# Pacing of the indirect scatter and gather transfers on the GpSimd queue

A Trainium2 kernel in raw Bass, reviewed for correctness before it was run.

## The reference

~~~python
import numpy as np
import jax
import jax.numpy as jnp
def _softmax(x, axis=-1):
    return jax.nn.softmax(x, axis=axis)
def _gelu(x):
    return jax.nn.gelu(x, approximate=True)
def _silu(x):
    return jax.nn.silu(x)
def _sigmoid(x):
    return jax.nn.sigmoid(x)
def _layernorm(x, axis=-1, eps=1e-05):
    m = jnp.mean(x, axis=axis, keepdims=True)
    v = jnp.var(x, axis=axis, keepdims=True)
    return (x - m) / jnp.sqrt(v + eps)
def _scatter_add(tgt, idx, src, axis=0):
    return tgt.at[idx].add(src)
def _segment_sum(src, seg, n):
    return jax.ops.segment_sum(src, seg, n)
kernel_name = 'mk_seq_postln_d2_jaxref_r8_69c835'
def setup_inputs(seed: int=0):
    np.random.seed(seed)
    _w = jnp.asarray
    def _L0_attn_setup():
        import jax, jax.numpy as jnp
        import numpy as np
        import math
        D_MODEL = 256
        N_HEADS = 16
        D_HEAD = 128
        BATCH = 2
        SEQ = 256
        key = jax.random.key(seed)
        ks = jax.random.split(key, 5)
        std = 0.02
        x = jax.random.normal(ks[0], (BATCH, SEQ, D_MODEL), dtype=jnp.float32)
        W_Q = std * jax.random.normal(ks[1], (N_HEADS, D_HEAD, D_MODEL), dtype=jnp.float32)
        W_K = std * jax.random.normal(ks[2], (N_HEADS, D_HEAD, D_MODEL), dtype=jnp.float32)
        W_V = std * jax.random.normal(ks[3], (N_HEADS, D_HEAD, D_MODEL), dtype=jnp.float32)
        W_O = std * jax.random.normal(ks[4], (N_HEADS, D_MODEL, D_HEAD), dtype=jnp.float32)
        return {'x': x, 'W_Q': W_Q, 'W_K': W_K, 'W_V': W_V, 'W_O': W_O}
    _L0_attn_in = _L0_attn_setup()
    def _L0_ffn_setup():
        import jax, jax.numpy as jnp
        import numpy as np
        HID = 256
        N_EXP = 32
        F_EXP = 96
        TOP_K = 6
        F_SH = 192
        B, S = (1, 128)
        key = jax.random.key(seed)
        ks = jax.random.split(key, 8)
        s = 0.02
        return {'hidden_states': jax.random.normal(ks[0], (B, S, HID), dtype=jnp.float32), 'gate_w': jax.random.normal(ks[1], (HID, N_EXP), dtype=jnp.float32) * s, 'wg': jax.random.normal(ks[2], (N_EXP, HID, F_EXP), dtype=jnp.float32) * s, 'wu': jax.random.normal(ks[3], (N_EXP, HID, F_EXP), dtype=jnp.float32) * s, 'wd': jax.random.normal(ks[4], (N_EXP, F_EXP, HID), dtype=jnp.float32) * s, 'sg': jax.random.normal(ks[5], (HID, F_SH), dtype=jnp.float32) * s, 'su': jax.random.normal(ks[6], (HID, F_SH), dtype=jnp.float32) * s, 'sd': jax.random.normal(ks[7], (F_SH, HID), dtype=jnp.float32) * s}
    _L0_ffn_in = _L0_ffn_setup()
    def _L1_attn_setup():
        import jax, jax.numpy as jnp
        import numpy as np
        B_, S, H = (2, 256, 256)
        E = 2 * H
        P = 64
        NH = E // P
        N = 64
        G = 1
        K = 4
        CS = 32
        CONV_DIM = E + 2 * G * N
        PROJ = E + CONV_DIM + NH
        EPS = 1e-06
        def segment_sum(a):
            l = a.shape[-1]
            a_exp = jnp.broadcast_to(a[..., None], (*a.shape, l))
            a_exp = jnp.where(jnp.tril(jnp.ones((l, l), bool), -1), a_exp, 0.0)
            s = jnp.cumsum(a_exp, axis=-2)
            return jnp.where(jnp.tril(jnp.ones((l, l), bool), 0), s, -jnp.inf)
        key = jax.random.key(seed)
        ks = jax.random.split(key, 8)
        s = 0.02
        return {'x': jax.random.normal(ks[0], (B_, S, H), jnp.float32), 'in_proj_w': jax.random.normal(ks[1], (PROJ, H), jnp.float32) * s, 'conv_w': jax.random.normal(ks[2], (CONV_DIM, K), jnp.float32) * s, 'conv_b': jnp.zeros((CONV_DIM,), jnp.float32), 'dt_bias': jax.random.uniform(ks[3], (NH,), jnp.float32, 0.0, 1.0), 'A_log': jnp.log(jax.random.uniform(ks[4], (NH,), jnp.float32, 1.0, 16.0)), 'D': jnp.ones((NH,), jnp.float32), 'norm_w': jnp.ones((E,), jnp.float32), 'out_proj_w': jax.random.normal(ks[5], (H, E), jnp.float32) * s}
    _L1_attn_in = _L1_attn_setup()
    def _L1_ffn_setup():
        import jax, jax.numpy as jnp
        import numpy as np
        H = 256
        I = 176
        E = 16
        G = 4
        TOPK_GROUP = 2
        K = 4
        SI = 2 * I
        SCALE = 1.0
        NORM = True
        B, S = (4, 64)
        def _swiglu(h):
            g, u = jnp.split(h, 2, axis=-1)
            return jax.nn.silu(g) * u
        def _combine_weights(xt, gate_w):
            T = xt.shape[0]
            scores = jax.nn.softmax(xt @ gate_w.T, axis=-1)
            group_scores = scores.reshape(T, G, E // G).max(axis=-1)
            _, gidx = jax.lax.top_k(group_scores, TOPK_GROUP)
            gmask = jnp.zeros((T, G), bool).at[jnp.arange(T)[:, None], gidx].set(True)
            emask = jnp.repeat(gmask, E // G, axis=1)
            masked = jnp.where(emask, scores, 0.0)
            w, eidx = jax.lax.top_k(masked, K)
            if NORM:
                w = w / (w.sum(-1, keepdims=True) + 1e-20)
            w = w * SCALE
            return jnp.zeros((T, E), xt.dtype).at[jnp.arange(T)[:, None], eidx].add(w)
        key = jax.random.key(seed)
        ks = jax.random.split(key, 6)
        sc = lambda fan_in: 1.0 / np.sqrt(fan_in)
        return {'x': jax.random.normal(ks[0], (B, S, H), jnp.float32), 'gate_w': jax.random.normal(ks[1], (E, H), jnp.float32) * sc(H), 'expert_up_w': jax.random.normal(ks[2], (E, 2 * I, H), jnp.float32) * sc(H), 'expert_down_w': jax.random.normal(ks[3], (E, H, I), jnp.float32) * sc(I), 'shared_up_w': jax.random.normal(ks[4], (2 * SI, H), jnp.float32) * sc(H), 'shared_down_w': jax.random.normal(ks[5], (H, SI), jnp.float32) * sc(SI)}
    _L1_ffn_in = _L1_ffn_setup()
    _d = {'L0_attn_x': _L0_attn_in['x'], 'L0_attn_W_Q': _L0_attn_in['W_Q'], 'L0_attn_W_K': _L0_attn_in['W_K'], 'L0_attn_W_V': _L0_attn_in['W_V'], 'L0_attn_W_O': _L0_attn_in['W_O'], 'L0_ffn_gate_w': _L0_ffn_in['gate_w'], 'L0_ffn_wg': _L0_ffn_in['wg'], 'L0_ffn_wu': _L0_ffn_in['wu'], 'L0_ffn_wd': _L0_ffn_in['wd'], 'L0_ffn_sg': _L0_ffn_in['sg'], 'L0_ffn_su': _L0_ffn_in['su'], 'L0_ffn_sd': _L0_ffn_in['sd'], 'L1_attn_in_proj_w': _L1_attn_in['in_proj_w'], 'L1_attn_conv_w': _L1_attn_in['conv_w'], 'L1_attn_conv_b': _L1_attn_in['conv_b'], 'L1_attn_dt_bias': _L1_attn_in['dt_bias'], 'L1_attn_A_log': _L1_attn_in['A_log'], 'L1_attn_D': _L1_attn_in['D'], 'L1_attn_norm_w': _L1_attn_in['norm_w'], 'L1_attn_out_proj_w': _L1_attn_in['out_proj_w'], 'L1_ffn_gate_w': _L1_ffn_in['gate_w'], 'L1_ffn_expert_up_w': _L1_ffn_in['expert_up_w'], 'L1_ffn_expert_down_w': _L1_ffn_in['expert_down_w'], 'L1_ffn_shared_up_w': _L1_ffn_in['shared_up_w'], 'L1_ffn_shared_down_w': _L1_ffn_in['shared_down_w']}
    _x0 = _d['L0_attn_x']
    _d['L0_attn_x'] = jax.random.normal(jax.random.fold_in(jax.random.key(seed), 1), (8, 256, 256), dtype=_x0.dtype)
    del _x0
    return _d
def reference(L0_attn_x, L0_attn_W_Q, L0_attn_W_K, L0_attn_W_V, L0_attn_W_O, L0_ffn_gate_w, L0_ffn_wg, L0_ffn_wu, L0_ffn_wd, L0_ffn_sg, L0_ffn_su, L0_ffn_sd, L1_attn_in_proj_w, L1_attn_conv_w, L1_attn_conv_b, L1_attn_dt_bias, L1_attn_A_log, L1_attn_D, L1_attn_norm_w, L1_attn_out_proj_w, L1_ffn_gate_w, L1_ffn_expert_up_w, L1_ffn_expert_down_w, L1_ffn_shared_up_w, L1_ffn_shared_down_w):
    def _L0_attn_ref(x, W_Q, W_K, W_V, W_O):
        import jax, jax.numpy as jnp
        import numpy as np
        import math
        D_MODEL = 256
        N_HEADS = 16
        D_HEAD = 128
        BATCH = 2
        SEQ = 256
        d_head = W_Q.shape[1]
        seq_len = x.shape[1]
        scale = 1.0 / math.sqrt(d_head)
        q = jnp.einsum('bsd,hed->bhse', x, W_Q)
        k = jnp.einsum('bsd,hed->bhse', x, W_K)
        v = jnp.einsum('bsd,hed->bhse', x, W_V)
        scores = jnp.einsum('bhse,bhme->bhsm', q, k) * scale
        causal = jnp.triu(jnp.ones((seq_len, seq_len), dtype=bool), k=1)
        scores = jnp.where(causal, jnp.float32(-1000000000.0), scores)
        pattern = jax.nn.softmax(scores, axis=-1)
        z = jnp.einsum('bhsm,bhme->bhse', pattern, v)
        out = jnp.einsum('bhse,hde->bsd', z, W_O)
        return out
    def _L0_ffn_ref(hidden_states, gate_w, wg, wu, wd, sg, su, sd):
        import jax, jax.numpy as jnp
        import numpy as np
        HID = 256
        N_EXP = 32
        F_EXP = 96
        TOP_K = 6
        F_SH = 192
        B, S = (1, 128)
        orig_shape = hidden_states.shape
        x = hidden_states.reshape(-1, HID)
        scores = jax.nn.sigmoid(x @ gate_w)
        topk_w, topk_i = jax.lax.top_k(scores, TOP_K)
        topk_w = topk_w / (jnp.sum(topk_w, axis=-1, keepdims=True) + 1e-20)
        combine = jnp.sum(jax.nn.one_hot(topk_i, N_EXP, dtype=topk_w.dtype) * topk_w[..., None], axis=1)
        g = jnp.einsum('td,edf->tef', x, wg)
        u = jnp.einsum('td,edf->tef', x, wu)
        act = jax.nn.silu(g) * u
        routed = jnp.einsum('tef,efd,te->td', act, wd, combine)
        routed = routed.reshape(orig_shape)
        shared = jax.nn.silu(hidden_states @ sg) * (hidden_states @ su) @ sd
        return routed + shared
    def _L1_attn_ref(x, in_proj_w, conv_w, conv_b, dt_bias, A_log, D, norm_w, out_proj_w):
        import jax, jax.numpy as jnp
        import numpy as np
        B_, S, H = (2, 256, 256)
        E = 2 * H
        P = 64
        NH = E // P
        N = 64
        G = 1
        K = 4
        CS = 32
        CONV_DIM = E + 2 * G * N
        PROJ = E + CONV_DIM + NH
        EPS = 1e-06
        def segment_sum(a):
            l = a.shape[-1]
            a_exp = jnp.broadcast_to(a[..., None], (*a.shape, l))
            a_exp = jnp.where(jnp.tril(jnp.ones((l, l), bool), -1), a_exp, 0.0)
            s = jnp.cumsum(a_exp, axis=-2)
            return jnp.where(jnp.tril(jnp.ones((l, l), bool), 0), s, -jnp.inf)
        b, s, _ = x.shape
        proj = x @ in_proj_w.T
        gate, hBC, dt = jnp.split(proj, [E, E + CONV_DIM], axis=-1)
        xp = jnp.pad(hBC, ((0, 0), (K - 1, 0), (0, 0)))
        conv = sum((xp[:, k:k + s, :] * conv_w[:, k] for k in range(K))) + conv_b
        hBC = jax.nn.silu(conv)
        h, Bm, Cm = jnp.split(hBC, [E, E + G * N], axis=-1)
        dt = jax.nn.softplus(dt + dt_bias)
        A = -jnp.exp(A_log)
        h = h.reshape(b, s, NH, P)
        Bm = jnp.tile(Bm.reshape(b, s, G, N), (1, 1, NH // G, 1))
        Cm = jnp.tile(Cm.reshape(b, s, G, N), (1, 1, NH // G, 1))
        pad = -s % CS
        D_res = D[:, None] * jnp.pad(h, ((0, 0), (0, pad), (0, 0), (0, 0)))
        h = h * dt[..., None]
        A_d = A * dt
        def chunk(t):
            t = jnp.pad(t, ((0, 0), (0, pad)) + ((0, 0),) * (t.ndim - 2))
            return t.reshape(b, -1, CS, *t.shape[2:])
        hc, Ac, Bc, Cc = (chunk(h), chunk(A_d), chunk(Bm), chunk(Cm))
        Ac = jnp.transpose(Ac, (0, 3, 1, 2))
        A_cs = jnp.cumsum(Ac, axis=-1)
        L = jnp.exp(segment_sum(Ac))
        Gm = jnp.einsum('bclhn,bcshn->bclsh', Cc, Bc)
        M = Gm * jnp.transpose(L, (0, 2, 3, 4, 1))
        Y_diag = jnp.einsum('bclsh,bcshp->bclhp', M, hc)
        decay = jnp.exp(A_cs[..., -1:] - A_cs)
        Bdec = Bc * jnp.transpose(decay, (0, 2, 3, 1))[..., None]
        states = jnp.einsum('bclhn,bclhp->bchpn', Bdec, hc)
        states = jnp.concatenate([jnp.zeros_like(states[:, :1]), states], axis=1)
        A_last = jnp.pad(A_cs[..., -1], ((0, 0), (0, 0), (1, 0)))
        dchunk = jnp.transpose(jnp.exp(segment_sum(A_last)), (0, 3, 2, 1))
        new_states = jnp.einsum('bzjh,bzhpn->bjhpn', dchunk, states)
        states = new_states[:, :-1]
        sdo = jnp.exp(A_cs)
        Y_off = jnp.einsum('bclhn,bchpn->bclhp', Cc, states) * jnp.transpose(sdo, (0, 2, 3, 1))[..., None]
        y = (Y_diag + Y_off).reshape(b, -1, NH, P) + D_res
        y = y[:, :s].reshape(b, s, E)
        yf = y * jax.nn.silu(gate)
        var = jnp.mean(yf * yf, axis=-1, keepdims=True)
        yn = norm_w * (yf * jax.lax.rsqrt(var + EPS))
        return yn @ out_proj_w.T
    def _L1_ffn_ref(x, gate_w, expert_up_w, expert_down_w, shared_up_w, shared_down_w):
        import jax, jax.numpy as jnp
        import numpy as np
        H = 256
        I = 176
        E = 16
        G = 4
        TOPK_GROUP = 2
        K = 4
        SI = 2 * I
        SCALE = 1.0
        NORM = True
        B, S = (4, 64)
        def _swiglu(h):
            g, u = jnp.split(h, 2, axis=-1)
            return jax.nn.silu(g) * u
        def _combine_weights(xt, gate_w):
            T = xt.shape[0]
            scores = jax.nn.softmax(xt @ gate_w.T, axis=-1)
            group_scores = scores.reshape(T, G, E // G).max(axis=-1)
            _, gidx = jax.lax.top_k(group_scores, TOPK_GROUP)
            gmask = jnp.zeros((T, G), bool).at[jnp.arange(T)[:, None], gidx].set(True)
            emask = jnp.repeat(gmask, E // G, axis=1)
            masked = jnp.where(emask, scores, 0.0)
            w, eidx = jax.lax.top_k(masked, K)
            if NORM:
                w = w / (w.sum(-1, keepdims=True) + 1e-20)
            w = w * SCALE
            return jnp.zeros((T, E), xt.dtype).at[jnp.arange(T)[:, None], eidx].add(w)
        Bq, Sq, _ = x.shape
        xt = x.reshape(-1, H)
        cw = _combine_weights(xt, gate_w)
        out = jnp.zeros_like(xt)
        for e in range(E):
            a = _swiglu(xt @ expert_up_w[e].T)
            out = out + cw[:, e:e + 1] * (a @ expert_down_w[e].T)
        out = out + _swiglu(xt @ shared_up_w.T) @ shared_down_w.T
        return out.reshape(Bq, Sq, H)
    x = L0_attn_x
    x = _layernorm(x + _L0_attn_ref(x, L0_attn_W_Q, L0_attn_W_K, L0_attn_W_V, L0_attn_W_O), axis=-1)
    x = _layernorm(x + _L0_ffn_ref(x, L0_ffn_gate_w, L0_ffn_wg, L0_ffn_wu, L0_ffn_wd, L0_ffn_sg, L0_ffn_su, L0_ffn_sd), axis=-1)
    x = _layernorm(x + _L1_attn_ref(x, L1_attn_in_proj_w, L1_attn_conv_w, L1_attn_conv_b, L1_attn_dt_bias, L1_attn_A_log, L1_attn_D, L1_attn_norm_w, L1_attn_out_proj_w), axis=-1)
    x = _layernorm(x + _L1_ffn_ref(x, L1_ffn_gate_w, L1_ffn_expert_up_w, L1_ffn_expert_down_w, L1_ffn_shared_up_w, L1_ffn_shared_down_w), axis=-1)
    return x
_drawn_inputs = setup_inputs
def setup_inputs(seed=0):
    import zlib
    import numpy as np
    out = dict(_drawn_inputs(seed))
    spreads = {'L1_attn_conv_b': (0.0, 0.1), 'L1_attn_D': (1.0, 0.2), 'L1_attn_norm_w': (1.0, 0.2)}
    factors = {'L0_attn_W_Q': 4.271,
     'L0_attn_W_K': 4.769,
     'L0_ffn_gate_w': 4.82,
     'L0_ffn_wg': 3.934,
     'L0_ffn_wu': 4.467,
     'L0_ffn_wd': 4.152,
     'L1_attn_dt_bias': 5.722,
     'L1_attn_A_log': 8.0}
    for name, (base, spread) in spreads.items():
        noise = np.random.default_rng([zlib.crc32(name.encode()), seed]).standard_normal(out[name].shape)
        drawn = base * np.exp(spread * noise) if base else spread * noise
        out[name] = jnp.asarray(drawn.astype(out[name].dtype))
    for name, factor in factors.items():
        out[name] = (out[name] * factor).astype(out[name].dtype)
    return out
~~~

## The kernel before

This version passed the check below.

Parts that the change does not touch are left out, as marked.

~~~python
from contextlib import ExitStack
import concourse.bass as bass
from concourse import mybir
F32 = mybir.dt.float32
F32R = mybir.dt.float32r
I32 = mybir.dt.int32
ALU = mybir.AluOpType
ACT = mybir.ActivationFunctionType
AX = mybir.AxisListType
P = 128
BATCH, SEQ, D = 8, 256, 256
T = BATCH * SEQ
TILES = T // P
DC = D // P
BANK = 512
LN_EPS = 1e-5
QUAD = 4
QUADS = TILES // QUAD
HEADS, DH = 16, 128
HG = 2
GROUPS = HEADS // HG
PAIRS = BATCH // 2
UNITS = PAIRS * HG * 2
JOBS = 2 * HG + 2
WQ, WK, WV, WO = 0, HG * DC * DH, 2 * HG * DC * DH, 3 * HG * DC * DH
WA = 3 * HG * DC * DH + HG * D
MASKED = -1e9 * DH ** 0.5
SCALE = DH ** -0.5
SEL = 40
OUT = -1e30
SENTINEL = -2e30
TAKEN = -3e30
HALF = P // 2
SLOT = 32
HALVES = 2
HALF_TILES = TILES // HALVES
HALF_T = T // HALVES
BLOCK = 128
BLOCK_BITS = 7
REGION = HALF_T
REGION_BITS = 10
L0 = dict(layer=0, experts=32, width=96, top=6, up=2 * 96)
L1 = dict(layer=1, experts=16, width=176, top=4, groups=4, top_groups=2, up=3 * P)
LAYERS = L0, L1
SHARED = 2
def most_blocks(f):
    return (HALF_T * f["top"] + f["experts"] * (BLOCK - 1)) // BLOCK
for _f in LAYERS:
    _f["blocks"] = most_blocks(_f)
    _f["spare"] = _f["blocks"] - HALF_T * _f["top"] // BLOCK
    _f["last_row"] = _f["experts"] * REGION + (_f["spare"] - 1) * BLOCK
    _f["down"] = DC * _f["up"]
    _f["cols"] = _f["down"] + (2 if _f["width"] > P else 1) * D
ZERO_ROWS = 1792
ZEROED = 6
XS_ROWS = ZERO_ROWS * ZEROED * (GROUPS - 1) // HALVES
assert max(f["last_row"] for f in LAYERS) + BLOCK <= XS_ROWS
E, NH, HP, NS, TAPS = 512, 8, 64, 64, 4
EJ = E // P
CJ = EJ + 1
PT = 2 * SEQ
SSM_EPS = 1e-6
ROW = 3 * P
IN_JOBS = 10
# ... lines 65 to 68 left out
STREAM = shared_blocks(L0, range(TILES))
FIRST = {}
for _f, _h in ((L0, 0), (L0, 1), (L1, 0), (L1, 1)):
    if (_f, _h) == (L1, 0):
        FIRST["shared", 0] = len(STREAM)
        STREAM += shared_blocks(L1, range(HALF_TILES))
    FIRST[_f["layer"], _h] = len(STREAM)
    STREAM += routed_blocks(_f, _h)
FIRST["shared", 1] = len(STREAM)
STREAM += shared_blocks(L1, range(HALF_TILES, TILES))
BLOCKS = len(STREAM)
LAST = {(f["layer"], h): n for n, (f, h, _, _) in enumerate(STREAM)}
SHARED_AT = {(f["layer"], t): n for n, (f, h, t, s) in enumerate(STREAM) if h is None and s == 0}
def is_routed(n):
    return STREAM[n][1] is not None
def gives_output(n):
    return is_routed(n) or STREAM[n][3] == SHARED - 1
ROUTED = [n for n in range(BLOCKS) if is_routed(n)]
ROUTED_OF = {n: r for r, n in enumerate(ROUTED)}
OUTPUTS = [0]
for _n in range(BLOCKS):
    OUTPUTS.append(OUTPUTS[-1] + gives_output(_n))
L0_ROUTED = HALVES * L0["blocks"]
XB_RING, OUT_RING = 4, 4
L1_RING = 4
L0_RING = 2 * L1_RING
def out_place(n):
    f, h, m, _ = STREAM[n]
    before = sum(-(-STREAM[FIRST[k]][0]["blocks"] // 2) for k in ((0, 0), (0, 1), (1, 0), (1, 1)) if FIRST[k] < FIRST[f["layer"], h])
    return before + m // 2, m % 2
def ring_of(r):
# ... lines 100 to 102 left out
    k = r % L1_RING
    return k, len(range(k, L0_ROUTED, L0_RING)) + r // L1_RING
def gathered(f, t):
    return sum(LAYERS[i]["top"] for i in range(2) for u in range(TILES)
               if (i, u) <= (f["layer"], t) and (i * TILES + u) % 2 == (f["layer"] * TILES + t) % 2)
FRONT = 30, 62
MARKS = (((0, FIRST[0, 1]), (27, FIRST[0, 1] + 28), (110, FIRST["shared", 0] - 18), (128, FIRST["shared", 0])),
         ((0, FIRST["shared", 0]), (27, FIRST["shared", 0] + 24), (110, FIRST[1, 1] - 18), (128, FIRST[1, 1] - 4)))
SLOTS_AT = {}
for _h in range(HALVES):
    for (_v, _n), (_w, _m) in zip(MARKS[_h], MARKS[_h][1:]):
        for _s in range(_v, _w):
            SLOTS_AT.setdefault(_n + (_s - _v) * (_m - _n) // (_w - _v), []).append((_h, _s))
def slots_at(n):
    return SLOTS_AT.get(n, ())
GATHERED = tuple(6 * j for j in range(HALF_TILES))
COMBINED = tuple((6 * j + 7, 6 * j + 8) for j in range(HALF_TILES))
SCATTERED = tuple(range(48, 60, 2)) + tuple(range(60, 70)), tuple(range(48, 64))
TAIL = FIRST[1, 1]
def tail_mix(j):
    return TAIL + 8 + 5 * j if j < HALF_TILES else FIRST["shared", 1] + (6, 9, 12, 15)[j - HALF_TILES]
def load_at(n):
    f, h, m, _ = STREAM[n]
    first = FIRST[f["layer"], h]
    if f is L0:
        weights = first - 5 if h == 0 and m < L0_RING - 1 else n - 6
    else:
        weights = first - 5 if h == 0 and m < L1_RING else n - 3
    return weights, max(n - 6, first - 4 + m // 2)
LOADS = {}
for _n in ROUTED:
    for _kind, _at in zip(("weights", "rows"), load_at(_n)):
        LOADS.setdefault(_at, []).append((_kind, _n))
def weigh_at(f, q):
    return FIRST[0, 0] + 4 + 4 * q if f is L0 else TAIL + (1, 4, 10, 15)[q]
TURNED = {12: [(0, 0)], 13: [(0, 1)], 14: [(1, 0)], 15: [(1, 1)], 18: [(2, 0)], 19: [(2, 1)]}
def program(nc, x_rows, x_cols, attn_w, l0_gate, l1_gate, l0_w, l1_w, l0_shared, l1_shared, in_w_rows, ssm_cols, out_w, out):
    with ExitStack() as ctx:
        def sem(name):
            return ctx.enter_context(nc.semaphore(name))
        def dram(name, shape):
            return nc.dram_tensor(name, shape, F32, kind="Internal").ap()
# ... lines 145 to 165 left out
        causal = keep("causal", [P, 2 * P])
        x = keep("x", [P, TILES, D])
        xT = nc.alloc_sbuf_tensor_at("xT", [P, DC, T], F32, offset=keep.at)
        xT_hi = keep("xT_hi", [P, DC, T], F32R)
        acc = nc.alloc_sbuf_tensor_at("acc", [P, TILES, D], F32, offset=keep.at)
        xT_lo = keep("xT_lo", [P, DC, T], F32R)
        stats = keep("stats", [P, TILES, 6])
        mv = keep("mv", [P, TILES, 2])
        var, rstd, rtmp = (keep(n, [P, TILES]) for n in ("var", "rstd", "rtmp"))
        psum = ctx.enter_context(nc.psum_tensor("psum", [P, 8, BANK], F32))
        x_loaded = sem("x_loaded")
# ... lines 177 to 203 left out
        S_BANK, PT_BANK, Z_BANK, O_BANK, QKV_BANK = 0, 2, 3, 4, 6
# ... lines 205 to 221 left out
        in_w = res("in_w", [P, IN_JOBS, DC, P])
        shared_w = [res(f"l{i}_shared_w", [P, SHARED, f["cols"]]) for i, f in enumerate(LAYERS)]
        ow = res("ow", [P, EJ, D])
        dt = nc.alloc_sbuf_tensor_at("dt", [NH, PT], F32, offset=res.at)
        zeros = res("zeros", [P, 1, BANK])
        gate_w = [res(f"l{i}_gate_w", [P, DC * f["experts"]]) for i, f in enumerate(LAYERS)]
        cols = res("cols", [P, CJ * (TAPS + 1) + 2 * EJ + 2])
        ones, before = res("ones", [P, P]), res("before", [P, P])
        region_start = [res(f"l{i}_region_start", [P, SLOT]) for i in range(2)]
        block_no, block_row = res("block_no", [P, 1]), res("block_row", [P, 1])
        logit, weight = (res(n, [P, QUAD, SLOT]) for n in ("logit", "weight"))
        choices = [res("l0_choice", [P, TILES, SEL]), res("l1_choice", [P, QUAD, 24])]
        chosen = res("chosen", [P, QUAD, SEL])
        top8, group_top8 = res("top8", [P, QUAD, 8]), res("group_top8", [P, QUAD, 8])
        group_choice, group_chosen = res("group_choice", [P, QUAD, 16]), res("group_chosen", [P, QUAD, 16])
        row_stat = res("row_stat", [P, QUAD])
        prefix = res("prefix", [P, HALVES * (HALF_TILES + 1), SLOT])
        mask, place, score = (res(n, [P, TILES, SLOT]) for n in ("mask", "place", "score"))
        places = res("places", [P, TILES, 8])
        row_of = res("row_of", [P, TILES, 8], I32)
        back_of = [res(f"l{i}_back_of", [P, TILES, 8], I32) for i in range(2)]
        mix_of = [res(f"l{i}_mix_of", [P, TILES, 8]) for i in range(2)]
        count_i, blocks_i = res("count_i", [P, SLOT], I32), res("blocks_i", [P, SLOT], I32)
        blocks_f, blocks_sum, jump = (res(n, [P, SLOT]) for n in ("blocks_f", "blocks_sum", "jump"))
# ... lines 246 to 254 left out
        MIX_RING, DECAY_RING, MIXES = 2, 2, 3
# ... lines 256 to 260 left out
        b_out = low("b_out", [P, OUT_RING, D])
        og = low("og", [P, MIX_RING, L0["top"], D])
        start_row = low("start_row", [P, 2, 3, P])
        conv = low("conv", [P, CJ, PT])
        rows = low("rows", [NH, 2, ROW])
        neg_abs = rows[:].rearrange("h b c -> h (b c)")[:, 0:PT]
        h_tok = low("h_tok", [P, 4, E])
        decay_all = low("decay_all", [P, DECAY_RING, 2 * ROW])
        hits = nc.alloc_sbuf_tensor_at("hits", [P, QUAD * L0["top"] * SLOT], F32, offset=low.at)
        silu_gate, square, square_sum = (low(n, [P, PT]) for n in ("silu_gate", "square", "square_sum"))
        gram = low("gram", [P, 2, ROW])
# ... lines 272 to 274 left out
        expert_w = l0_w, l1_w
        xs = [dram(f"xs{h}", [XS_ROWS, D]) for h in range(HALVES)]
        os = [[dram(f"l{i}_os{h}", [f["blocks"] * BLOCK, D]) for h in range(HALVES)] for i, f in enumerate(LAYERS)]
        decay_dram = dram("decay_dram", [PAIRS, NH, 2 * ROW])
        small_loaded, xs_zeroed, tables_set = sem("small_loaded"), sem("xs_zeroed"), sem("tables_set")
# ... lines 280 to 285 left out
        counted, count_read, rows_summed, rows_turned, rows_known, weighed = (
            sem(n) for n in ("counted", "count_read", "rows_summed", "rows_turned", "rows_known", "weighed"))
        scattered = [sem(f"scattered{q}") for q in range(QUADS)]
        xb_loaded = [sem(f"xb_loaded{i}") for i in range(XB_RING)]
        bw_loaded = [sem(f"bw_loaded{i}") for i in range(L0_RING)]
        b_stored = [sem(f"b_stored{i}") for i in range(2)]
        xb_turned, xbT_ready, gu_ready, b_gated_ready, bt_ready = (sem(n) for n in ("xb_turned", "xbT_ready", "gu_ready", "b_gated_ready", "bt_ready"))
        b_down_done, b_copied = sem("b_down_done"), sem("b_copied")
        og_loaded = [sem(f"og_loaded{i}") for i in range(MIX_RING)]
        combined = sem("combined")
        start_ready, a_exp, a_ready, ow_scaled = (sem(n) for n in ("start_ready", "a_exp", "a_ready", "ow_scaled"))
# ... lines 297 to 305 left out
        TURN_BANK, GU_BANK, DOWN_BANK = 0, 1, 3
        A_BANK, B_BANK, C_BANK, D_BANK = 4, 5, 6, 7
        RANK_AT, COUNT_AT, ROWS_AT = P, 2 * P, 2 * P + SLOT
        LAST_OUT = GROUPS * 2 * PAIRS
# ... lines 310 to 314 left out
        JOB_DT, JOB_BC, JOB_H, JOB_G = 0, 1, 2, 6
        CONV_OF = {JOB_BC: EJ, **{JOB_H + j: j for j in range(EJ)}}
        def chain(out_ap, pairs, start=True, stop=True, **kw):
            for n, (w, m) in enumerate(pairs):
                last = nc.tensor.matmul(out_ap, w, m, start=start and n == 0, stop=stop and n == len(pairs) - 1, **kw)
            return last
        def per_row(t):
# ... lines 322 to 348 left out
        def _(sp):
            def next_group(g):
# ... lines 351 to 353 left out
                else:
                    sp.dma_start(aw_raw[:], attn_w[bass.ds(g + 1, 1)].rearrange("a p n -> p (a n)")).then_inc(aw_loaded, 16)
                for k in range(ZEROED):
                    n = ZEROED // HALVES * g + k // HALVES
                    by_part = xs[k % HALVES].rearrange("(n p r) d -> n p (r d)", p=P, r=ZERO_ROWS // P)
                    dst = by_part[n] if isinstance(n, int) else by_part[bass.ds(n, 1)].rearrange("a p w -> p (a w)")
                    sp.dma_start(dst.rearrange("p (a w) -> p a w", w=BANK), zeros[:].to_broadcast([P, ZERO_ROWS // P * D // BANK, BANK])) \
                        .then_inc(xs_zeroed, 16)
# ... lines 362 to 366 left out
            sp.dma_start(x[:], x_rows.rearrange("(i p) d -> p i d", p=P)).then_inc(x_loaded, 16)
            for i, g in enumerate((l0_gate, l1_gate)):
                sp.dma_start(gate_w[i][:], g.rearrange("p c e -> p (c e)")).then_inc(small_loaded, 16)
            sp.dma_start(cols[:], ssm_cols).then_inc(small_loaded, 16)
            for i, w in enumerate((l0_shared, l1_shared)):
                sp.dma_start(shared_w[i][:], w).then_inc(small_loaded, 16)
            sp.dma_start(in_w[:], in_w_rows).then_inc(small_loaded, 16)
# ... lines 374 to 380 left out
            def first_row_of(n):
                f, h, m, _ = STREAM[n]
                key = f["layer"], h, m // 8
                if key not in rows_of:
                    if m == 0:
                        sp.wait_ge(rows_known, HALVES * f["layer"] + h + 1)
                    while len(rows_of) > 1:
                        del rows_of[next(iter(rows_of))]
                    a = m // 8 * 8
                    _, rows_of[key] = nc.values_load_multi_w_load_instructions(
                        rows_at[f["layer"]][h][0:1, a:a + 8], engines=[mybir.EngineType.SP], min_val=0, max_val=f["last_row"],
                        skip_runtime_bounds_check_because="a sum over all experts of rows that exist, whoever chose what")
                return rows_of[key][m % 8]
            def weights_load(n):
# ... lines 395 to 403 left out
                sp.dma_start(bw[:, k * f["cols"]:(k + 1) * f["cols"]],
                             expert_w[f["layer"]][bass.ds(row >> REGION_BITS, 1)].rearrange("a p w -> p (a w)")).then_inc(bw_loaded[k], 16)
            def rows_load(n):
                f, h, m, _ = STREAM[n]
                r = ROUTED_OF[n]
                row = first_row_of(n)
                if m == 0:
                    for q in (2 * h, 2 * h + 1):
                        sp.wait_ge(scattered[q], 16 * QUAD * (L0["top"] + f["layer"] * L1["top"]))
                wait(sp, xb_turned, r - XB_RING + 1)
                sp.dma_start(xb[:, r % XB_RING, :], xs[h][bass.ds(row, BLOCK)]).then_inc(xb_loaded[r % XB_RING], 16)
            def block_store(n):
                f, h, m, _ = STREAM[n]
# ... lines 417 to 420 left out
                sp.wait_ge(b_copied, OUTPUTS[n + 1])
                sp.dma_start(os[f["layer"]][h][a * BLOCK:(m + 1) * BLOCK].rearrange("(i p) d -> p i d", p=P),
                             b_out[:, 2 * (pair % 2):2 * (pair % 2) + i + 1, :]).then_inc(b_stored[pair % 2], 16)
            def later_move(p):
                sp.wait_ge(conv_ready, CJ * p + 1)
                sp.dma_start(later[:], conv[NS:2 * NS, EJ, :]).then_inc(later_moved, 16)
            def rows_store(p):
                sp.wait_ge(rows_ready, p + 1)
                sp.dma_start(decay_dram[p], rows[:].rearrange("h b c -> h (b c)")).then_inc(rows_stored, 16)
            def decay_load(p, hd):
                g = p * NH + hd
# ... lines 432 to 440 left out
            for n in range(BLOCKS + 1):
                for kind, b in LOADS.get(n, ()):
                    if kind == "rows":
                        rows_load(b)
                for kind, b in LOADS.get(n, ()):
# ... lines 446 to 457 left out
                            if o == 9 + (2 * hd if hd >= DECAY_RING else 0):
                                decay_load(p, hd)
                for q in range(2):
                    if n == tail_mix(QUAD * q + 3) + 5:
                        store(q)
            for q in range(2, QUADS):
                store(q)
            sp.wait_ge(stored, 16 * QUADS)
        @block.gpsimd
        def _(pool):
            pool.memset(ident[:], 0.0).then_inc(const_ready, 1)
            pool.memset(causal[:], 0.0).then_inc(const_ready, 1)
            pool.wait_ge(const_ready, 2)
            pool.affine_select(out=ident[:], in_=ident[:], compare_op=ALU.not_equal, fill=1.0, base=0,
                               pattern=[[-1, P]], channel_multiplier=1).then_inc(const_ready, 1)
            pool.affine_select(out=causal[:, P:2 * P], in_=causal[:, P:2 * P], compare_op=ALU.is_ge, fill=MASKED,
                               base=0, pattern=[[-1, P]], channel_multiplier=1).then_inc(const_ready, 1)
            pool.memset(zeros[:], 0.0).then_inc(const_ready, 1)
            def low_part(g, part):
                pool.wait_ge(aw_hi_done, 4 * g + part + 1)
                w = slice(part * WK, (part + 1) * WK)
                pool.tensor_tensor(aw_lo[:, w], aw_raw[:, w], aw_hi[:, w].bitcast(F32), ALU.subtract).then_inc(aw_split, 1)
            def group(g):
                low_part(g, 3)
                for part in range(3):
                    low_part(g + 1, part)
            for part in range(3):
                low_part(0, part)
            for i in range(2):
                pool.memset(choices[i][:], SENTINEL).then_inc(tables_set, 1)
            pool.memset(group_choice[:], SENTINEL).then_inc(tables_set, 1)
            pool.memset(prefix[:], 0.0).then_inc(tables_set, 1)
            pool.memset(ones[:], 1.0).then_inc(tables_set, 1)
            pool.wait_ge(tables_set, 5)
            pool.affine_select(out=before[:], in_=ones[:], compare_op=ALU.is_gt, fill=0.0, base=0,
                               pattern=[[1, P]], channel_multiplier=-1).then_inc(tables_set, 1)
            for i in range(2):
                pool.iota(region_start[i][:], pattern=[[REGION, SLOT]], base=1, channel_multiplier=0,
                          allow_small_or_imprecise_dtypes=True).then_inc(tables_set, 1)
            pool.iota(block_no[:], pattern=[[0, 1]], base=0, channel_multiplier=1, allow_small_or_imprecise_dtypes=True).then_inc(tables_set, 1)
            pool.iota(block_row[:], pattern=[[0, 1]], base=0, channel_multiplier=BLOCK, allow_small_or_imprecise_dtypes=True).then_inc(tables_set, 1)
            group(0)
            with pool.Fori(1, GROUPS - 1) as g:
                group(g)
            low_part(GROUPS - 1, 3)
            def scatter(f, q, part=None):
                if part in (None, 0):
                    if f["layer"] == 0 and q == 0:
                        pool.wait_ge(xs_zeroed, 16 * ZEROED * (GROUPS - 1))
                    pool.wait_ge(placed, QUADS * f["layer"] + q + 1)
                rows = [(t, k) for t in range(QUAD * q, QUAD * (q + 1)) for k in range(f["top"])]
                for t, k in rows if part is None else rows[part:part + 1]:
                    pool.indirect_dma_start(xs[q // 2], bass.IndirectOffsetOnAxis(ap=row_of[:, t, k:k + 1], axis=0), x[:, t, :], None) \
                        .then_inc(scattered[q], 16)
            def all_stored(f, h):
                pairs = out_place(LAST[f["layer"], h])[0] + 1
                for i in range(2):
                    pool.wait_ge(b_stored[i], 16 * len(range(i, pairs, 2)))
                pool.wait_ge(weighed, QUADS * f["layer"] + 2 * h + 2)
            def gather(f, t, ks):
                i = f["layer"] * TILES + t
                if ks[0] == 0:
                    wait(pool, combined, i - MIX_RING + 1)
                for k in ks:
                    pool.indirect_dma_start(og[:, i % MIX_RING, k, :], None, os[f["layer"]][t // HALF_TILES],
                                            bass.IndirectOffsetOnAxis(ap=back_of[f["layer"]][:, t, k:k + 1], axis=0)).then_inc(og_loaded[i % MIX_RING], 16)
            def ssm_constants():
                pool.wait_ge(o_added, LAST_OUT)
                for b in range(2):
                    pool.memset(start_row[:, b, 1, :], 0.0)
                    for i in (0, 2):
                        pool.tensor_copy(start_row[:, b, i, :], ident[:])
                pool.memset(ones_col[:], 1.0).then_inc(start_ready, 1)
            def mixes(p, hd):
                g = NH * p + hd
                pool.wait_ge(since_ready, g + 1)
                pool.wait_ge(gram_copied, 2 * p + 2)
                pool.tensor_tensor(mix[:, g % MIXES], mix[:, g % MIXES], gram[:], ALU.mult).then_inc(mix_ready, 1)
            def square_add(p, j):
                pool.wait_ge(square_ready, EJ * p + j + 1)
                pool.tensor_tensor(square_sum[:], square_sum[:], square[:], ALU.add).then_inc(square_added, 1)
            for q in range(QUADS):
                scatter(L0, q)
                if q == 1:
                    ssm_constants()
            for n in range(FIRST[0, 1], BLOCKS):
                for h, v in slots_at(n):
                    if v == 0:
                        all_stored(L0, h)
                    for j in range(HALF_TILES):
                        k = v - GATHERED[j]
                        if 0 <= k < L0["top"]:
                            gather(L0, HALF_TILES * h + j, (k,))
                    for i in range(2):
                        p, o = 2 * h + i, v - FRONT[i]
                        for hd in range(NH):
                            if o == 13 + 2 * hd:
                                mixes(p, hd)
                        for j in range(1, EJ):
                            if o == 20 + 4 * j:
                                square_add(p, j)
                        if o in SCATTERED[i]:
                            scatter(L1, p, SCATTERED[i].index(o))
                if n == tail_mix(0) - 3:
                    all_stored(L1, 0)
                for j in range(HALF_TILES):
                    if n == tail_mix(j) - 3:
                        gather(L1, j, range(L1["top"]))
            all_stored(L1, 1)
            for t in range(HALF_TILES, TILES):
                gather(L1, t, range(L1["top"]))
        @block.scalar
        def _(act):
            def tokens_high(q):
                act.wait_ge(xT_loaded[q], 16)
                act.activation(xT_hi[:, :, q * BANK:(q + 1) * BANK], xT_raw[:, :, q * BANK:(q + 1) * BANK],
                               ACT.Copy).then_inc(xT_hi_ready, 1)
            def high_part(g, part):
                if part == 0:
                    act.wait_ge(aw_loaded, 16 * g + 16)
                w = slice(part * WK, (part + 1) * WK)
                act.activation(aw_hi[:, w], aw_raw[:, w], ACT.Copy).then_inc(aw_hi_done, 1)
            def qkv_high(g, bp, j):
# ... lines 581 to 593 left out
            def group(g, next_group, norm):
                for i, jobs, more_jobs, u_s, u_t, u_v, u_o in attn_schedule(next_group):
# ... lines 596 to 598 left out
                    if 10 <= i < 13 and next_group:
                        act.wait_ge(qkv_ready, (g + 1) * (PAIRS * JOBS) - (3, 2, 0)[i - 10])
                        high_part(g + 1, i - 10)
                    if u_s is not None:
                        u = u_s
                        act.wait_ge(s_masked, g * UNITS + u + 1)
# ... lines 605 to 610 left out
                    for bp, j in jobs:
                        qkv_high(g, bp, j)
                    if u_t is not None:
                        u = u_t
                        act.wait_ge(pT_ready, g * UNITS + u + 1)
                        act.activation(pT_last[:, u % 2, :], psum[:, PT_BANK, 2 * P:3 * P], ACT.Copy)
                        act.activation(pT_hi[:, u % 2, :], psum[:, PT_BANK, 0:2 * P], ACT.Copy).then_inc(pT_hi_ready, 1)
                    if u_v is not None:
                        u = u_v
                        act.wait_ge(z_ready, g * UNITS + u + 1)
# ... lines 621 to 628 left out
            tokens_high(0)
            for part in range(3):
                high_part(0, part)
            for j in range(JOBS):
                qkv_high(0, 0, j)
# ... lines 634 to 679 left out
            def step_decays(p):
                act.wait_ge(dt_ready, p + 1)
                act.wait_ge(a_ready, 1)
                steps = dt[:].rearrange("h (b t) -> h b t", b=2)
                act.activation(rows[:, :, 0:SEQ], steps, ACT.Exp, scale=a_col[0:NH, :])
                act.activation(rows[:, :, SEQ:ROW], steps[:, :, P:SEQ], ACT.Exp, scale=a_col[0:NH, :]).then_inc(decay_ready, 1)
            def conv_start(p, k):
                i = CONV_OF[k]
# ... lines 688 to 755 left out
        def _(dve):
            steps = [0]
            def chained(ins):
                steps[0] += 1
                ins.then_inc(dve_step, 1)
                dve.wait_ge(dve_step, steps[0])
            def inverse_root(root, value, tmp):
                chained(dve.tensor_scalar(root.bitcast(I32), value.bitcast(I32), 1, None, ALU.logical_shift_right))
                chained(dve.tensor_scalar(root.bitcast(I32), root.bitcast(I32), -1, 0x5f3759df, ALU.mult, ALU.add))
                for _ in range(3):
                    chained(dve.tensor_tensor(tmp, root, root, ALU.mult))
                    chained(dve.scalar_tensor_tensor(tmp, tmp, -0.5, value, ALU.mult, ALU.mult))
                    chained(dve.scalar_tensor_tensor(root, tmp, 1.5, root, ALU.add, ALU.mult))
            def tokens_low(q):
# ... lines 770 to 832 left out
            def choose(f, q):
                e, top, wide = f["experts"], f["top"], f["experts"] + 8
                choice = choices[0][:, QUAD * q:QUAD * (q + 1), :] if f["layer"] == 0 else choices[1][:]
                for i in range(QUAD):
                    last = dve.max(top8[:, i, :], choice[:, i, :])
                chained(last)
                chained(dve.memset(top8[:, :, top:8], SENTINEL))
                for i in range(QUAD):
                    last = dve.match_replace(chosen[:, i, 0:wide], top8[:, i, :], choice[:, i, 0:wide], TAKEN)
                chained(last)
                chained(dve.tensor_scalar(by_expert(mask, f)[:, QUAD * q:QUAD * (q + 1), :], chosen[:, :, 0:e], TAKEN, None, ALU.is_equal))
                for t in range(QUAD * q, QUAD * (q + 1)):
                    u = t + t // HALF_TILES
                    ins = dve.tensor_tensor(prefix[:, u + 1, 0:e], prefix[:, u, 0:e], mask[:, t, 0:e], ALU.add)
                    if t < QUAD * (q + 1) - 1:
# ... lines 848 to 850 left out
            def slots(f, q):
                gi, e, top = QUADS * f["layer"] + q, f["experts"], f["top"]
                tiles = slice(QUAD * q, QUAD * (q + 1))
                of = by_expert(place, f)[:, tiles, :]
# ... lines 855 to 861 left out
                chained(last)
                dve.tensor_scalar(row_of[:, tiles, 0:top], places[:, tiles, 0:top], -1.0, None, ALU.add).then_inc(placed, 1)
            def table(f, h):
                e, k = slice(0, f["experts"]), HALVES * f["layer"] + h
# ... lines 866 to 897 left out
            def rows_back(f, q):
                e, top, h = f["experts"], f["top"], q // 2
                tiles = slice(QUAD * q, QUAD * (q + 1))
                of = by_expert(place, f)[:, tiles, :]
# ... lines 902 to 906 left out
                chained(last)
                dve.tensor_scalar(back_of[f["layer"]][:, tiles, 0:top], places[:, tiles, 0:top], -1.0, None, ALU.add)
            def weights_of(f, q):
                e, top = f["experts"], f["top"]
                tiles = slice(QUAD * q, QUAD * (q + 1))
                wn = weight[:, :, 0:e]
                hit = hits[:, 0:QUAD * top * e].rearrange("p (i k e) -> p i k e", k=top, e=e)
                for i in range(QUAD):
                    t = QUAD * q + i
                    last = dve.tensor_tensor(hit[:, i], place[:, t, 0:e].rearrange("p (a e) -> p a e", a=1).to_broadcast([P, top, e]),
                                             per_row(places[:, t, 0:top]).to_broadcast([P, top, e]), ALU.is_equal)
                chained(last)
                for i in range(QUAD):
                    last = dve.tensor_tensor(hit[:, i], hit[:, i], wn[:, i, :].rearrange("p (a e) -> p a e", a=1).to_broadcast([P, top, e]), ALU.mult)
                chained(last)
                dve.tensor_reduce(mix_of[f["layer"]][:, tiles, 0:top], hit, AX.X, ALU.add).then_inc(weighed, 1)
                dve.wait_ge(weighed, QUADS * f["layer"] + q + 1)
            def combine(f, t, ks):
                i = f["layer"] * TILES + t
                if ks[0] == 0:
                    dve.wait_ge(b_copied, OUTPUTS[SHARED_AT[f["layer"], t] + SHARED])
                    chained(dve.tensor_tensor(x[:, t, :], x[:, t, :], acc[:, t, :], ALU.add))
                    dve.wait_ge(og_loaded[i % MIX_RING], 16 * gathered(f, t))
                for k in ks:
                    ins = dve.scalar_tensor_tensor(x[:, t, :], og[:, i % MIX_RING, k, :], mix_of[f["layer"]][:, t, k:k + 1], x[:, t, :], ALU.mult, ALU.add)
                    if k < f["top"] - 1:
                        chained(ins)
                if ks[-1] == f["top"] - 1:
                    ins.then_inc(combined, 1)
                    dve.wait_ge(combined, i + 1)
# ... lines 937 to 947 left out
            def group(g, next_group, norm):
                for i, jobs, more_jobs, u_s, u_t, u_v, u_o in attn_schedule(next_group):
                    if u_s is not None:
                        u = u_s
                        if u >= 2:
# ... lines 953 to 966 left out
                    for bp, j in jobs:
                        qkv_low(g, bp, j)
                    if u_t is not None:
                        u = u_t
                        dve.wait_ge(pT_hi_ready, g * UNITS + u + 1)
                        dve.tensor_tensor(pT_lo[:, u % 2, :], psum[:, PT_BANK, 0:2 * P], pT_hi[:, u % 2, :].bitcast(F32),
                                          ALU.subtract).then_inc(pT_lo_ready, 1)
                    if u_v is not None:
                        u = u_v
                        dve.wait_ge(z_hi_ready, g * UNITS + u + 1)
                        dve.tensor_tensor(zT_lo[:, u % 2, :], psum[:, Z_BANK, 0:SEQ], zT_hi[:, u % 2, :].bitcast(F32),
                                          ALU.subtract).then_inc(z_lo_ready, 1)
                    for bp, j in more_jobs:
                        qkv_low(g, bp, j)
                    if u_o is not None and unit(u_o)[1] == HG - 1:
                        bp, _, b = unit(u_o)
                        dve.wait_ge(o_ready, g * (2 * PAIRS) + 2 * bp + b + 1)
# ... lines 984 to 1023 left out
            def starts(p):
                dve.wait_ge(decay_ready, p + 1)
                dve.memset(rows[:].rearrange("h b (i c) -> h b i c", i=3)[:, :, 0:3:2, 0:1], 0.0).then_inc(rows_ready, 1)
            def taps(p, k):
                i = CONV_OF[k]
# ... lines 1029 to 1074 left out
            for n in range(BLOCKS):
# ... lines 1076 to 1095 left out
                if n == 11:
# ... lines 1097 to 1099 left out
                    out_scale()
                for f in LAYERS:
                    for q in range(QUADS):
                        if n == weigh_at(f, q):
# ... lines 1104 to 1108 left out
                for h, v in slots_at(n):
                    for j in range(HALF_TILES):
                        for part in range(2):
                            if v == COMBINED[j][part]:
                                combine(L0, HALF_TILES * h + j, range(3 * part, 3 * part + 3))
                    for i in range(2):
                        p, o = 2 * h + i, v - FRONT[i]
# ... lines 1116 to 1159 left out
                        if o == (-9 if i else -2):
                            ln_rows(1, p)
                for j in range(HALF_TILES + QUAD):
                    if n == tail_mix(j):
                        combine(L1, j, range(L1["top"]))
                for q in range(2):
                    if n == tail_mix(QUAD * q + 3) + 1:
                        ln_stats(q, combined, TILES + QUAD * (q + 1))
                        ln_root(q)
                        ln_rows(3, q)
            for q in range(2, QUADS):
                if q == QUADS - 1:
                    for t in range(QUAD * q, QUAD * (q + 1)):
                        combine(L1, t, range(L1["top"]))
                ln_stats(q, combined, TILES + QUAD * (q + 1))
                ln_root(q)
                ln_rows(3, q)
        @block.tensor
        def _(pe):
# ... lines 1179 to 1266 left out
            def count(f, h):
                e = f["experts"]
                pe.wait_ge(rank_read, QUADS * f["layer"] + (3 if f["layer"] == 0 and h == 0 else 2 * h + 2))
                pe.matmul(psum[:, count_bank(f, h), COUNT_AT:COUNT_AT + e], ones[:], prefix[:, (HALF_TILES + 1) * h + HALF_TILES, 0:e], start=True, stop=True) \
                    .then_inc(counted, 1)
            def rows_turn(f, h):
                pe.wait_ge(rows_summed, HALVES * f["layer"] + h + 1)
                pe.transpose(psum[0:1, count_bank(f, h), ROWS_AT:ROWS_AT + P], first_row[:], ident[:]).then_inc(rows_turned, 1)
            def group(g, next_group, norm):
                for i, jobs, more_jobs, u_s, u_t, u_v, u_o in attn_schedule(next_group):
                    if u_s is not None:
                        scores(g, u_s)
                    for bp, j in jobs:
                        qkv_job(g, bp, j)
                    if u_t is not None:
                        transposes(g, u_t)
                    if u_v is not None:
                        values(g, u_v)
                    for bp, j in more_jobs:
                        qkv_job(g, bp, j)
                    if u_o is not None:
                        output(g, u_o)
                    for q, c in TURNED.get(i, ()) if norm else ():
# ... lines 1290 to 1304 left out
            def project(p, k):
                part = slice(p * PT, (p + 1) * PT)
                chain(psum[:, proj_bank(k), :], [(in_w[:, k, c, :], xT[:, c, part]) for c in range(DC)]).then_inc(proj_ready, 1)
            def turn_steps(p):
                pe.wait_ge(dt_ready, p + 1)
# ... lines 1310 to 1546 left out
def kernel(**inputs):
# ... lines 1548 to 1551 left out
    aps = {n: nc.dram_tensor(n, v.shape, mybir.dt.from_np(v.dtype), kind="ExternalInput").ap() for n, v in arrays.items()}
    out = nc.dram_tensor("out", (T, D), F32, kind="ExternalOutput").ap()
# ... lines 1554 to 1557 left out
~~~

## The change

The change bounds how many indirect transfers GpSimd has outstanding. All scatters into `xs` and gathers from `os` now go through one helper, `transfer`. It keeps the last two transfers with the semaphore value each is expected to reach, and waits for the older before it issues another. The values follow from the existing per-quad `scattered` and per-ring-slot `og_loaded` counts, so no semaphore is added and the consumers' waits stay as they were.

~~~diff
--- before.py
+++ after.py
@@ -499,17 +499,25 @@
             group(0)
             with pool.Fori(1, GROUPS - 1) as g:
                 group(g)
             low_part(GROUPS - 1, 3)
+            latest = []
+            def transfer(*args, done, value):
+                if len(latest) == 2:
+                    pool.wait_ge(*latest.pop(0))
+                pool.indirect_dma_start(*args).then_inc(done, 16)
+                latest.append((done, value))
             def scatter(f, q, part=None):
                 if part in (None, 0):
                     if f["layer"] == 0 and q == 0:
                         pool.wait_ge(xs_zeroed, 16 * ZEROED * (GROUPS - 1))
                     pool.wait_ge(placed, QUADS * f["layer"] + q + 1)
+                earlier = f["layer"] * QUAD * L0["top"]
                 rows = [(t, k) for t in range(QUAD * q, QUAD * (q + 1)) for k in range(f["top"])]
-                for t, k in rows if part is None else rows[part:part + 1]:
-                    pool.indirect_dma_start(xs[q // 2], bass.IndirectOffsetOnAxis(ap=row_of[:, t, k:k + 1], axis=0), x[:, t, :], None) \
-                        .then_inc(scattered[q], 16)
+                for r, (t, k) in enumerate(rows):
+                    if part in (None, r):
+                        transfer(xs[q // 2], bass.IndirectOffsetOnAxis(ap=row_of[:, t, k:k + 1], axis=0), x[:, t, :], None,
+                                 done=scattered[q], value=16 * (earlier + r + 1))
             def all_stored(f, h):
                 pairs = out_place(LAST[f["layer"], h])[0] + 1
                 for i in range(2):
                     pool.wait_ge(b_stored[i], 16 * len(range(i, pairs, 2)))
@@ -517,11 +525,13 @@
             def gather(f, t, ks):
                 i = f["layer"] * TILES + t
                 if ks[0] == 0:
                     wait(pool, combined, i - MIX_RING + 1)
+                earlier = sum(LAYERS[j // TILES]["top"] for j in range(i % MIX_RING, i, MIX_RING))
                 for k in ks:
-                    pool.indirect_dma_start(og[:, i % MIX_RING, k, :], None, os[f["layer"]][t // HALF_TILES],
-                                            bass.IndirectOffsetOnAxis(ap=back_of[f["layer"]][:, t, k:k + 1], axis=0)).then_inc(og_loaded[i % MIX_RING], 16)
+                    transfer(og[:, i % MIX_RING, k, :], None, os[f["layer"]][t // HALF_TILES],
+                             bass.IndirectOffsetOnAxis(ap=back_of[f["layer"]][:, t, k:k + 1], axis=0),
+                             done=og_loaded[i % MIX_RING], value=16 * (earlier + k + 1))
             def ssm_constants():
                 pool.wait_ge(o_added, LAST_OUT)
                 for b in range(2):
                     pool.memset(start_row[:, b, 1, :], 0.0)
~~~

## The check

The check is the build for the chip, then a run in the instruction-level simulator with its race detector on. The run must end, and the outputs must be finite and agree with the reference within bounds. The ways it can end:

A. it passes
B. a data race: two accesses to the same memory (SBUF, PSUM or DRAM) that nothing orders, a PSUM bank conflict among them
C. a semaphore race: a wait that different increments can meet, or an increment or clear that is not ordered with a wait and can change what the wait sees
D. deadlock or hang: instructions wait on each other for ever, whether the build finds the cycle, the simulator stops, or the run times out
E. NaN or inf turns up in an output or on the way
F. wrong values: finite, but they differ from the reference by more than the check allows
G. a read of memory that was never written or still holds another tile's data, or an access out of bounds
H. the build refuses the kernel: no space, an operand or instruction that the hardware rules do not allow, or a check of the builder such as low-precision accumulation
I. the chip stops the program with an error

## The review, before the run

**Intermediate waits on a shared semaphore (least trusted).** `transfer` waits with `pool.wait_ge(*latest.pop(0))` when two transfers are recorded. Within one quad both recorded transfers increment the same `scattered[q]`.

Take `scatter(L0, 0)`. Transfer 0 is issued with value 16 and transfer 1 with value 32. Before transfer 2, GpSimd waits for `scattered[0] >= 16`. Nothing has waited for transfer 0 before transfer 1 was issued, so both may be adding to the semaphore at that moment.

The Trainium skill's page "DMA: Bandwidth & Descriptors" says a software-generated DMA collects its 16 from sixteen engines that finish independently. It warns that two DMAs in flight on one semaphore can fill each other's count. Fifteen increments of transfer 0 plus one of transfer 1 meet the wait while a part of transfer 0 is still moving. Being on the same queue does not order the completions.

The pattern repeats at values 16, 32, … 368 in each L0 quad, which makes 23 waits below the total of 384. The L1 scatters have it whenever two of one quad are adjacent in `latest`. The gathers have it on `og_loaded[i % MIX_RING]`, with up to five such waits per L0 tile and up to three per L1 tile. Only the last value of a group needs every increment issued so far.

The old code never waited on an intermediate value here. SP waits for `16 * QUAD * (L0["top"] + f["layer"] * L1["top"])`, and DVE waits for `16 * gathered(f, t)`. Both are full totals. The rings `xb_loaded` and `bw_loaded` hold one semaphore per slot, which avoids this case. No line closes the suspicion for `transfer`.

**Do the totals agree?** Yes.
- L0 gives 4·6 = 24 transfers per quad, which is 384. L1 starts from `earlier = f["layer"] * QUAD * L0["top"]` = 24 and adds 16, which ends at 640. That is what SP waits for.
- For gathers, `range(i % MIX_RING, i, MIX_RING)` sums the tops of earlier tiles of the same parity. Adding k + 1 ends at `gathered(f, t)`, with a final value of 16·(8·6 + 8·4) = 1280. Tiles are gathered in rising `i`.

**Selection of parts.** `part in (None, r)` issues all rows for None and one row otherwise. Both tuples in `SCATTERED` have 16 entries, matching the 16 L1 rows of a quad.

**Deadlock.** Each popped wait names a transfer already issued, and its own index and data waits came before it. It completes without help from another engine. Entries left over between phases name counts that will be reached, and no visible line clears these semaphores. GpSimd is slowed, not blocked for ever.

**Data hazards.** No data is newly read because of the new waits. `og` reuse still follows `wait(pool, combined, i - MIX_RING + 1)`. The scatters still follow `placed` and `xs_zeroed`. SP reads `xs` only after the totals. An early pass of the ambiguous wait therefore corrupts no value; it only lets a third transfer start too soon. A detector that judges only memory accesses would stay silent.

**Operands and build.** The positional arguments of both `indirect_dma_start` calls are unchanged in order, and `done` and `value` are keyword-only. There are no new buffers, semaphores or shapes.

**Numerics and uninitialised reads.** Nothing computed changes, and the rows scattered and gathered are the same.

The verdict rests on whether the semaphore check treats adjacent transfers on the GpSimd queue as ordered in completion. The chip does not order them, and the kernel's other rings are built as though they were not.

Chances: A 0.25, B 0.04, C 0.65, D 0.02, E 0.00, F 0.01, G 0.01, H 0.02, I 0.00.

Forecast: C

## The result

The version failed with a semaphore race.

~~~text
SemaphoreRace: Pool (I-4728) waits for semaphore $157 scattered0 >= 16, which can be met by Pool (I-4722) (incremented it to 16) and also by Pool (I-4725) (incremented it to 32): on hardware the wait may pass after either.
~~~

## The repair

A later version passed the same check. Against the failing version:

~~~diff
--- before.py
+++ after.py
@@ -494,24 +494,27 @@
             for i in range(2):
                 pool.iota(region_start[i][:], pattern=[[REGION, SLOT]], base=1, channel_multiplier=0,
                           allow_small_or_imprecise_dtypes=True).then_inc(tables_set, 1)
             pool.iota(block_no[:], pattern=[[0, 1]], base=0, channel_multiplier=1, allow_small_or_imprecise_dtypes=True).then_inc(tables_set, 1)
             pool.iota(block_row[:], pattern=[[0, 1]], base=0, channel_multiplier=BLOCK, allow_small_or_imprecise_dtypes=True).then_inc(tables_set, 1)
             group(0)
             with pool.Fori(1, GROUPS - 1) as g:
                 group(g)
             low_part(GROUPS - 1, 3)
-            latest = []
+            latest = {}
             def transfer(*args, done, value):
-                if len(latest) == 2:
-                    pool.wait_ge(*latest.pop(0))
+                if latest.get("count") == 2:
+                    for semaphore, v in latest["values"]:
+                        pool.wait_ge(semaphore, v)
+                    latest.clear()
                 pool.indirect_dma_start(*args).then_inc(done, 16)
-                latest.append((done, value))
+                latest["values"] = [(s, v) for s, v in latest.get("values", ()) if s is not done] + [(done, value)]
+                latest["count"] = latest.get("count", 0) + 1
             def scatter(f, q, part=None):
                 if part in (None, 0):
                     if f["layer"] == 0 and q == 0:
                         pool.wait_ge(xs_zeroed, 16 * ZEROED * (GROUPS - 1))
                     pool.wait_ge(placed, QUADS * f["layer"] + q + 1)
                 earlier = f["layer"] * QUAD * L0["top"]
                 rows = [(t, k) for t in range(QUAD * q, QUAD * (q + 1)) for k in range(f["top"])]
                 for r, (t, k) in enumerate(rows):
                     if part in (None, r):
~~~

## Why

**The fault.** `transfer` keeps the two newest transfers and, before a third, runs `pool.wait_ge(*latest.pop(0))`. That waits for the older transfer's value while the newer one, already issued, may be adding to the same semaphore.

**How the message comes about.** `scatter(L0, 0)` is the first user of `scattered[0]`.

1. Row 0 is issued; `latest` holds value 16. Its 16 increments are those the tool gives to I-4722.
2. Row 1 is issued with no wait; `latest` holds values 16 and 32. The tool gives this increment, to 32, to I-4725.
3. Before row 2, the helper pops `(scattered[0], 16)` and issues the wait that the tool calls I-4728.

By step 3, 32 increments are on their way and the wait asks for 16. Nothing had waited for row 0 before row 1 was issued. Either transfer, or a mix of both, can supply the count. The simulator saw the semaphore reach 16 and then 32 in order, but it reports the race because the program does not enforce that order.

The arithmetic of `value` is correct, and every value is reached. In this helper a value of 16·(r+1) identifies row r only if no later increment of that semaphore has been issued when the wait comes. In an L0 quad this fails for rows 0 to 22 and holds only for row 23, at 384. The gathers have the same form on `og_loaded[i % MIX_RING]`. The run stopped at the first case, so no run shows a report for the others.

**The repair.** Three things in it work together.

- The wait now comes only when `latest.get("count") == 2`, and it covers every recorded semaphore, not just the oldest entry.
- The list built with `if s is not done` drops the older value of the same semaphore. For rows 0 and 1 only 32 remains, and 32 needs every increment issued so far. Had both values stayed in the list, the ambiguous wait for 16 would still be emitted.
- `latest.clear()` starts the next pair after the previous one has fully landed. The next wait on that semaphore is for 64, again the full total issued, and the pattern continues.

This cures the race: each wait emitted by the helper equals the total issued on its semaphore, so no proper subset of the transfers issued on it can meet it. The price is visible in the code. The sliding window of two becomes batches of two, drained to zero before the next is issued. No run shown measures that cost.

With the visible schedule the groups hold 24, 16, 6 or 4 transfers, all even, so a pair stays within one semaphore. The list of several semaphores guards the case where a pair spans two.

**What has nothing to do with it.** The rewritten row loop with `part in (None, r)`, both `earlier` offsets, and the argument order of `indirect_dma_start` are not part of the fault; the repair diff does not touch them. The consumers' waits for full totals in SP and DVE are also unaffected. The version before the change had no waits on `scattered` or `og_loaded` in these functions and passed.

**Not settled.** Another cure would be separate semaphores for transfers in flight together, keeping the sliding window; not run. Nothing shown says whether the kernel needs the bound on outstanding transfers at all.

## On a chip

The ambiguity is real on a chip: the Trainium skill's page "DMA: Bandwidth & Descriptors" says a transfer's 16 increments come from engines that finish independently and that two transfers sharing a semaphore can fill each other's count. In the visible code an early pass only lets a third transfer start while the first is unfinished, because SP and DVE still wait for full totals, so no wrong data follows from what is shown. Whether exceeding the intended bound would do other harm is not shown.

## The review in hindsight

The review was right, and the step that decided it was following `latest` for the first three rows: "Fifteen increments of transfer 0 plus one of transfer 1 meet the wait while a part of transfer 0 is still moving." It named `scattered[0] >= 16` with two transfers outstanding, which is the wait in the tool's message.

It also separated two questions that are easy to mix: whether the values add up, which they do, and whether a value identifies one transfer, which it does not. Its count of 23 ambiguous waits per L0 quad holds when the trips are followed, since the wait for 368 comes after row 23 has been issued.

It left a quarter of the chance on a pass, depending on whether the checker takes the queue as ordered. The result settles that for these two adjacent indirect transfers: the checker does not.

## What to carry to other kernels

When a change throttles DMAs by waiting for "the older of two", check whether both increment the same semaphore. A wait below the total issued so far does not by itself identify a transfer, even when all come from one queue and every total is right. Either wait for the full count issued so far, as the repair that passed does, or give each transfer in flight its own semaphore, as the skill's DMA page advises.
